# Edge stage of the graph layer: the last batch split in two (with a shifted seam table), and the column joins of the final three batches given to the Vector engine

A Trainium2 kernel in raw Bass, reviewed for correctness before it was run.

## The reference

~~~python
import numpy as np
import jax
import jax.numpy as jnp
def _softmax(x, axis=-1):
    return jax.nn.softmax(x, axis=axis)
def _gelu(x):
    return jax.nn.gelu(x, approximate=True)
def _silu(x):
    return jax.nn.silu(x)
def _sigmoid(x):
    return jax.nn.sigmoid(x)
def _layernorm(x, axis=-1, eps=1e-05):
    m = jnp.mean(x, axis=axis, keepdims=True)
    v = jnp.var(x, axis=axis, keepdims=True)
    return (x - m) / jnp.sqrt(v + eps)
def _scatter_add(tgt, idx, src, axis=0):
    return tgt.at[idx].add(src)
def _segment_sum(src, seg, n):
    return jax.ops.segment_sum(src, seg, n)
kernel_name = 'mk_gnn_preln_d1_gnn_r8_7d2c9c'
def setup_inputs(seed: int=0):
    np.random.seed(seed)
    _w = jnp.asarray
    def _rec_inputs():
        import jax
        import jax.numpy as jnp
        _gk = jax.random.key(seed)
        x = -0.000202 + 1 * jax.random.normal(jax.random.fold_in(_gk, 1), (6250, 128), jnp.float32)
        src = jax.random.randint(jax.random.fold_in(_gk, 2), (100000,), 0, 6250, jnp.int32)
        dst = jnp.minimum((6250 * jax.random.uniform(jax.random.fold_in(_gk, 3), (100000,)) ** 2.0).astype(jnp.int32), 49999)
        _o = jnp.argsort(dst, stable=True)
        src = src[_o]
        dst = dst[_o]
        edge_type_8 = jax.random.randint(jax.random.fold_in(_gk, 12), (100000,), 0, 8, jnp.int32)
        node_type_8 = jax.random.randint(jax.random.fold_in(_gk, 13), (6250,), 0, 8, jnp.int32)
        return (x, src, dst, edge_type_8, node_type_8)
    x, src, dst, edge_type_8, node_type_8 = _rec_inputs()
    def _L0_gnn_setup():
        import jax, jax.numpy as jnp
        import numpy as np
        N = 6250
        E = 50000
        HID = 128
        H = 8
        HS = HID // H
        TN = 8
        R = 8
        L = 2
        OUT = 128
        EPS = 1e-05
        SQRT_D = float(np.sqrt(HS))
        def typed_linear(x, types, W):
            out = jnp.zeros((x.shape[0], W.shape[-1]), x.dtype)
            for t in range(W.shape[0]):
                out = out + jnp.where((types == t)[:, None], x @ W[t], 0.0)
            return out
        def rel_apply(h, etype, W):
            out = jnp.zeros_like(h)
            for r in range(W.shape[1]):
                out = out + jnp.where((etype == r)[:, None, None], jnp.einsum('ehi,hio->eho', h, W[:, r]), 0.0)
            return out
        def gt_layer(x, src, dst, ntype, etype, Wk, Wq, Wv, Wa, pri, Watt, Wmsg, skip, g, b):
            n = x.shape[0]
            k = typed_linear(x, ntype, Wk).reshape(n, H, HS)
            q = typed_linear(x, ntype, Wq).reshape(n, H, HS)
            v = typed_linear(x, ntype, Wv).reshape(n, H, HS)
            k_j, q_i, v_j = (k[src], q[dst], v[src])
            kw = rel_apply(k_j, etype, Watt)
            a = (kw * q_i).sum(-1) * pri[:, etype].T / SQRT_D
            amax = jax.ops.segment_max(a, dst, num_segments=n)
            ex = jnp.exp(a - amax[dst])
            den = jax.ops.segment_sum(ex, dst, num_segments=n)
            alpha = ex / (den[dst] + 1e-16)
            m = rel_apply(v_j, etype, Wmsg)
            agg = jax.ops.segment_sum(alpha[..., None] * m, dst, num_segments=n)
            out = jax.nn.silu(typed_linear(agg.reshape(n, HID), ntype, Wa))
            al = jax.nn.sigmoid(skip[ntype])[:, None]
            out = out * al + x * (1.0 - al)
            mu = out.mean(-1, keepdims=True)
            var = ((out - mu) ** 2).mean(-1, keepdims=True)
            return (out - mu) / jnp.sqrt(var + EPS) * g + b
        key = jax.random.key(seed)
        ks = jax.random.split(key, 12)
        s = 1.0 / np.sqrt(HID)
        sh = 1.0 / np.sqrt(HS)
        return {'x': jax.random.normal(ks[0], (N, HID), jnp.float32), 'edge_index': jax.random.randint(ks[1], (2, E), 0, N, dtype=jnp.int32), 'ntype': jax.random.randint(ks[2], (N,), 0, TN, dtype=jnp.int32), 'etype': jax.random.randint(ks[3], (E,), 0, R, dtype=jnp.int32), 'Wk': jax.random.normal(ks[4], (L, TN, HID, HID), jnp.float32) * s, 'Wq': jax.random.normal(ks[5], (L, TN, HID, HID), jnp.float32) * s, 'Wv': jax.random.normal(ks[6], (L, TN, HID, HID), jnp.float32) * s, 'Wa': jax.random.normal(ks[7], (L, TN, HID, HID), jnp.float32) * s, 'pri': jnp.ones((L, H, R), jnp.float32), 'Watt': jax.random.normal(ks[8], (L, H, R, HS, HS), jnp.float32) * sh, 'Wmsg': jax.random.normal(ks[9], (L, H, R, HS, HS), jnp.float32) * sh, 'skip': jnp.ones((L, TN), jnp.float32), 'ln_g': jnp.ones((L, HID), jnp.float32), 'ln_b': jnp.zeros((L, HID), jnp.float32), 'Wff': jax.random.normal(ks[10], (HID, OUT), jnp.float32) * s, 'bff': jnp.zeros((OUT,), jnp.float32)}
    _L0_gnn_all = _L0_gnn_setup()
    _L0_gnn_in = {k: v for k, v in _L0_gnn_all.items() if k in ('Wk', 'Wq', 'Wv', 'Wa', 'pri', 'Watt', 'Wmsg', 'skip', 'ln_g', 'ln_b', 'Wff', 'bff')}
    del _L0_gnn_all
    return {'x': x, 'src': src, 'dst': dst, 'edge_type_8': edge_type_8, 'node_type_8': node_type_8, 'L0_gnn_Wk': _L0_gnn_in['Wk'], 'L0_gnn_Wq': _L0_gnn_in['Wq'], 'L0_gnn_Wv': _L0_gnn_in['Wv'], 'L0_gnn_Wa': _L0_gnn_in['Wa'], 'L0_gnn_pri': _L0_gnn_in['pri'], 'L0_gnn_Watt': _L0_gnn_in['Watt'], 'L0_gnn_Wmsg': _L0_gnn_in['Wmsg'], 'L0_gnn_skip': _L0_gnn_in['skip'], 'L0_gnn_ln_g': _L0_gnn_in['ln_g'], 'L0_gnn_ln_b': _L0_gnn_in['ln_b'], 'L0_gnn_Wff': _L0_gnn_in['Wff'], 'L0_gnn_bff': _L0_gnn_in['bff']}
def reference(x, src, dst, edge_type_8, node_type_8, L0_gnn_Wk, L0_gnn_Wq, L0_gnn_Wv, L0_gnn_Wa, L0_gnn_pri, L0_gnn_Watt, L0_gnn_Wmsg, L0_gnn_skip, L0_gnn_ln_g, L0_gnn_ln_b, L0_gnn_Wff, L0_gnn_bff):
    import jax
    import jax.numpy as jnp
    def _L0_gnn_ref(x, edge_index, ntype, etype, Wk, Wq, Wv, Wa, pri, Watt, Wmsg, skip, ln_g, ln_b, Wff, bff):
        import jax, jax.numpy as jnp
        import numpy as np
        N = 6250
        E = 50000
        HID = 128
        H = 8
        HS = HID // H
        TN = 8
        R = 8
        L = 2
        OUT = 128
        EPS = 1e-05
        SQRT_D = float(np.sqrt(HS))
        def typed_linear(x, types, W):
            out = jnp.zeros((x.shape[0], W.shape[-1]), x.dtype)
            for t in range(W.shape[0]):
                out = out + jnp.where((types == t)[:, None], x @ W[t], 0.0)
            return out
        def rel_apply(h, etype, W):
            out = jnp.zeros_like(h)
            for r in range(W.shape[1]):
                out = out + jnp.where((etype == r)[:, None, None], jnp.einsum('ehi,hio->eho', h, W[:, r]), 0.0)
            return out
        def gt_layer(x, src, dst, ntype, etype, Wk, Wq, Wv, Wa, pri, Watt, Wmsg, skip, g, b):
            n = x.shape[0]
            k = typed_linear(x, ntype, Wk).reshape(n, H, HS)
            q = typed_linear(x, ntype, Wq).reshape(n, H, HS)
            v = typed_linear(x, ntype, Wv).reshape(n, H, HS)
            k_j, q_i, v_j = (k[src], q[dst], v[src])
            kw = rel_apply(k_j, etype, Watt)
            a = (kw * q_i).sum(-1) * pri[:, etype].T / SQRT_D
            amax = jax.ops.segment_max(a, dst, num_segments=n)
            ex = jnp.exp(a - amax[dst])
            den = jax.ops.segment_sum(ex, dst, num_segments=n)
            alpha = ex / (den[dst] + 1e-16)
            m = rel_apply(v_j, etype, Wmsg)
            agg = jax.ops.segment_sum(alpha[..., None] * m, dst, num_segments=n)
            out = jax.nn.silu(typed_linear(agg.reshape(n, HID), ntype, Wa))
            al = jax.nn.sigmoid(skip[ntype])[:, None]
            out = out * al + x * (1.0 - al)
            mu = out.mean(-1, keepdims=True)
            var = ((out - mu) ** 2).mean(-1, keepdims=True)
            return (out - mu) / jnp.sqrt(var + EPS) * g + b
        src, dst = (edge_index[0], edge_index[1])
        emb = x
        for l in range(L):
            emb = gt_layer(emb, src, dst, ntype, etype, Wk[l], Wq[l], Wv[l], Wa[l], pri[l], Watt[l], Wmsg[l], skip[l], ln_g[l], ln_b[l])
        return emb @ Wff + bff
    edge_index = jnp.stack([src, dst])
    h = jnp.maximum(_layernorm(x, axis=-1), 0.0)
    x = x + _L0_gnn_ref(h, edge_index, node_type_8, edge_type_8, L0_gnn_Wk, L0_gnn_Wq, L0_gnn_Wv, L0_gnn_Wa, L0_gnn_pri, L0_gnn_Watt, L0_gnn_Wmsg, L0_gnn_skip, L0_gnn_ln_g, L0_gnn_ln_b, L0_gnn_Wff, L0_gnn_bff)
    return x
_drawn_inputs = setup_inputs
def setup_inputs(seed=0):
    import zlib
    import numpy as np
    out = dict(_drawn_inputs(seed))
    spreads = {'L0_gnn_pri': (1.0, 0.2),
     'L0_gnn_skip': (1.0, 0.2),
     'L0_gnn_ln_g': (1.0, 0.2),
     'L0_gnn_ln_b': (0.0, 0.1),
     'L0_gnn_bff': (0.0, 0.1)}
    factors = {}
    for name, (base, spread) in spreads.items():
        noise = np.random.default_rng([zlib.crc32(name.encode()), seed]).standard_normal(out[name].shape)
        drawn = base * np.exp(spread * noise) if base else spread * noise
        out[name] = jnp.asarray(drawn.astype(out[name].dtype))
    for name, factor in factors.items():
        out[name] = (out[name] * factor).astype(out[name].dtype)
    return out
~~~

## The kernel before

This version passed the check below.

Parts that the change does not touch are left out, as marked.

~~~python
import concourse.bass as bass
from concourse import mybir
from contextlib import ExitStack
F32 = mybir.dt.float32
BF16 = mybir.dt.bfloat16
I32 = mybir.dt.int32
ALU = mybir.AluOpType
ACT = mybir.ActivationFunctionType
AX = mybir.AxisListType
P = 128
N = 6250
E = 100000
D = 128
H = 8
HS = D // H
TN = 8
R = 8
L = 2
NT = 50
NP = NT * P
TT = N // P + TN
AWAY = 1e6
G = 14
GH = G * H
B = 56
U = 3
T = B * G
EP = T * P
Q = 112
K7 = T // Q
W = K7 * P
NB = 16
BIG = 1e30
EPS = 1e-5
NOWHERE = 200
# ... lines 36 to 44 left out
def constants(nc, sb, sem, weights):
# ... lines 46 to 63 left out
    with nc.sbuf_tensor("iota_i", [P, P], I32) as iota_i, nc.Block() as block:
        @block.gpsimd
        def _(pool):
            g = nc.gpsimd
            g.memset(c["ones"][:, :], 1.0).then_inc(made, 1)
            g.iota(iota_i[:, :], [[1, P]], base=0, channel_multiplier=0).then_inc(made, 1)
            g.iota(c["number_i"][:, :], [[0, 1]], base=0, channel_multiplier=1).then_inc(made, 1)
# ... lines 71 to 86 left out
        def _(dve):
            dve.wait_ge(made, 9)
            nc.vector.tensor_copy(c["number"][:, :], c["number_i"][:, :]).then_inc(copied, 1)
            nc.vector.tensor_copy(c["row"][:, :], iota_i[:, :]).then_inc(copied, 1)
            nc.vector.tensor_copy(c["type_iota"][:, :], iota_i[:, 0:TN]).then_inc(copied, 1)
            nc.vector.tensor_reduce(c["head_of_row"][:, :],
                                    c["ident"][0:GH, 0:GH].rearrange("p (g h) -> p h g", h=H),
                                    axis=AX.X, op=ALU.add).then_inc(copied, 1)
    return c
def load_linears(engine, c, weights, l):
# ... lines 97 to 101 left out
def edge_lists(nc, c, sem, x, ntype, dst, src, etype, edge_dst, edge_key, unsorted, tab, scratch, weights):
    full = E // W
    rest = E - full * W
    EVEN = 96
    s = Signals(sem, "lists")
    with ExitStack() as st:
        sb = lambda n, sh, d=F32: st.enter_context(nc.sbuf_tensor(n, sh, d))
        pb = lambda n, sh: st.enter_context(nc.psum_tensor(n, sh, F32))
# ... lines 110 to 126 left out
        with nc.Block() as block:
# ... lines 128 to 234 left out
            def _(pe):
# ... lines 236 to 240 left out
                t.matmul(ps_before[:, 0:TN * NT], c["before"][:, :], kinds, start=True, stop=True)
                t.matmul(ps_all[:, 0:TN * NT], c["ones"][:, :], kinds, start=True, stop=True).then_inc(s["pe"], 1)
                pe.wait_ge(s["ready"], 3)
                for i in range(NT):
# ... lines 245 to 270 left out
def edge_sort(nc, c, sem, edge_dst, edge_key, unsorted, slots):
    s = Signals(sem, "sort")
    C1, C2 = 10, 6
    with ExitStack() as st:
        sb = lambda n, sh, d=F32: st.enter_context(nc.sbuf_tensor(f"s_{n}", sh, d))
# ... lines 276 to 281 left out
        ps = st.enter_context(nc.psum_tensor("s_ps", [P, P], F32))
        ps1 = st.enter_context(nc.psum_tensor("s_ps1", [P, 1], F32))
# ... lines 284 to 289 left out
        with nc.Block() as block:
# ... lines 291 to 303 left out
            def _(dve):
# ... lines 305 to 313 left out
                with where_unsorted(dve):
# ... lines 315 to 320 left out
                    with dve.Fori(0, T) as t:
# ... lines 322 to 333 left out
                        then(v.tensor_copy(number[:, bass.ds(t, 1)], rank[:, :]))
                        then(v.tensor_tensor(total[:, :], total[:, :], held[:, :], ALU.add), wait=False)
                    then = chain(4 + T * C1)
                    dve.wait_ge(s["loaded"], 48)
# ... lines 338 to 353 left out
            def _(pe):
                with where_unsorted(pe):
                    with pe.Fori(0, T) as t:
                        pe.wait_ge(s["dv"], t * C1 + 7)
                        nc.tensor.matmul(ps[:, :], c["ones"][:, :], diag[:, :], start=True, stop=True).then_inc(s["pe"], 1)
                    pe.wait_ge(s["dv"], 4 + T * C1 + 1)
                    nc.tensor.matmul(ps1[:, :], c["before"][:, :], run[:, NT - 1:NT], start=True, stop=True).then_inc(s["pe"], 1)
            @block.gpsimd
            def _(pool):
# ... lines 363 to 366 left out
                with where_unsorted(pool):
                    pool.wait_ge(s["slots"], 16)
                    ready()
                    with pool.Fori(0, T) as t:
# ... lines 371 to 374 left out
                        ready()
                        g.indirect_dma_start(out=slots[:, :], out_offset=at(idx), in_=total[:, :], in_offset=None).then_inc(s["put"], 16)
                        pool.wait_ge(s["put"], (t + 1) * 16)
                        ready()
# ... lines 379 to 394 left out
def edge_tables(nc, c, sem, x, edge_dst, edge_key, tab, scratch):
    s = Signals(sem, "tables")
    with ExitStack() as st:
        sb = lambda n, sh, d=F32: st.enter_context(nc.sbuf_tensor(n, sh, d))
# ... lines 399 to 406 left out
        HOTS = 4
        ROUNDS = B // HOTS
        AHEAD = 10
# ... lines 410 to 419 left out
        ps_t = [st.enter_context(nc.psum_tensor(f"e_ps_t{u}", [P, K7 + 1, P], F32)) for u in range(2)]
        ps_h = st.enter_context(nc.psum_tensor("e_ps_h", [P, NT], F32))
        ps_s = st.enter_context(nc.psum_tensor("e_ps_s", [P, 256], F32))
        ps_slot = st.enter_context(nc.psum_tensor("e_ps_slot", [P, 512], F32))
        LOADS = 2
        TL = TT // LOADS
        x_in = [s[f"x_in{n}"] for n in range(LOADS)]
        tiles_of = lambda a: a.rearrange("p (q k) -> p k q", k=K7)
        with nc.Block() as block:
            @block.sync
            def _(sp):
# ... lines 431 to 435 left out
                with nc.allow_non_contiguous_dma(reason="a few words, once"):
                    sp.dma_start(w0_d[:, 0:K7], w0_i[0:Q:2, :]).then_inc(s["stored"], 16)
                    sp.dma_start(w0_d[:, K7:G], w0_i[1:Q:2, :]).then_inc(s["stored"], 16)
                    sp.dma_start(w0_d[:, G:NB], w0_i[0:Q:2, 0:NB - G]).then_inc(s["stored"], 16)
                sp.dma_start(scratch["new"].rearrange("(p w) -> p w", w=K7), new_f[:, :]).then_inc(s["stored"], 16)
                sp.dma_start(scratch["pas"].rearrange("(p w) -> p w", w=K7), pas_f[:, :]).then_inc(s["stored"], 16)
# ... lines 442 to 543 left out
            def _(act):
                act.wait_ge(s["pe"], 3)
                nc.scalar.activation(tiles_of(lo_t[:, :]), ps_t[1][:, 0:K7, 0:Q], ACT.Copy).then_inc(s["lows"], 1)
                act.wait_ge(s["rank_ps"], 1)
                nc.scalar.activation(tiles_of(tab["rank"][:, :]), ps_t[1][:, 0:K7, 0:Q], ACT.Copy).then_inc(s["rank_t"], 1)
            @block.tensor
            def _(pe):
# ... lines 551 to 574 left out
                t.matmul(ps_s[:, 64:64 + NT], c["before"][:, :], has[:, :], start=True, stop=True)
                t.matmul(ps_s[:, 128:128 + NT], c["ones"][:, :], has[:, :], start=True, stop=True).then_inc(s["pe"], 1)
                pe.wait_ge(s["slots"], 2)
                for i in range(NT):
# ... lines 579 to 595 left out
FLAG_STEPS = (10, 20, 30, 40)
def node_stage(nc, c, s, own, spent, l, tab, scratch, acc, weights, out):
    first, last = l == 0, l == L
    KV, NQ, AG = 3, 3, 8
    ABOUT = 4
    GROUPS = -(-NT // ABOUT)
    HALF_R = R * 2 * HS
# ... lines 603 to 607 left out
    with ExitStack() as st:
        sb = lambda n, sh, d=F32: st.enter_context(nc.sbuf_tensor(f"n{l}_{n}", sh, d))
        pb = lambda n, sh: st.enter_context(nc.psum_tensor(f"n{l}_{n}", sh, F32))
# ... lines 611 to 646 left out
        with nc.Block(no_gpsimd_drain=True) as block:
            @block.sync
            def _(sp):
# ... lines 650 to 652 left out
                if not first:
                    a_d = scratch["agg"].rearrange("(p t) d -> p t d", t=NT)
                    for k in range(GROUPS):
                        n = min(ABOUT, NT - k * ABOUT)
                        sp.wait_ge(s["agg_a" if k % 2 else "agg_v"], k // 2 + 1)
                        load(a_d[:, k * ABOUT:k * ABOUT + n, :], agg[:, k * ABOUT:k * ABOUT + n, :], s["agg_out"])
                if last:
# ... lines 660 to 665 left out
            def _(dve):
# ... lines 667 to 693 left out
                def weights_of(i):
# ... lines 695 to 697 left out
                    if i >= 3:
                        dve.wait_ge(s["qkv"], i - 2)
                    v.tensor_copy(w_of[i % 3][:, :, :], w_all[:, bass.ds(k, 1), :, :].rearrange("p o a d -> p (o a) d")).then_inc(s["w_of"], 1)
                def linear_of(i):
                    k = kind(i, True)
                    if i == 0:
                        dve.wait_ge(c["w_in"], 16 * (3 + 4 * min(l, L - 1) + l // L))
                    if i >= 3:
                        dve.wait_ge(s["lin"], i - 2)
                    v.tensor_copy(wa[i % 3][:, :], wa_all[:, bass.ds(k, 1), :].rearrange("p o d -> p (o d)")).then_inc(s["wa_of"], 1)
                def residual(i):
                    v.tensor_tensor(h[:, i, :], h[:, i, :], gain_in[:, :], ALU.mult).then_inc(s["h_gain"], 1)
# ... lines 710 to 722 left out
                def statistics(i):
# ... lines 724 to 726 left out
                    if i >= 2:
                        dve.wait_ge(s["mean_var"], i - 1)
                    v.bn_stats(stats[u][:, :], xr[:, i, 0:D] if first else h[:, i, :]).then_inc(s["stats"], 1)
                def moments(i):
                    dve.wait_ge(s["stats"], i + 1)
# ... lines 732 to 744 left out
                def normalise(i):
                    dve.wait_ge(s["rstd"], i // 4 + 1)
                    v.tensor_scalar(h[:, i, :], h[:, i, :], mean_var[:, i, 0:1], rstd[:, i:i + 1],
                                    ALU.subtract, ALU.mult).then_inc(s["norm"], 1)
                def flags(k):
                    part = slice(k * B // 4, (k + 1) * B // 4)
                    of, ranks = tab["seam"][:, part, :], tab["ranks"][:, part, :]
                    v.memset(of[:, :, 0:P + 1:P], 0.0).then_inc(s["flag_ends"], 1)
                    v.tensor_tensor(of[:, :, 1:P], ranks[:, :, 1:P], ranks[:, :, 0:P - 1], ALU.subtract).then_inc(s["flag_steps"], 1)
                    dve.wait_ge(s["flag_steps"], k + 1)
                    v.tensor_scalar(of[:, :, 1:P], of[:, :, 1:P], -BIG, None, ALU.mult).then_inc(s["flag_ends"], 1)
                def rows_out(i, q):
                    if q == 2:
# ... lines 758 to 806 left out
            def _(act):
                a = nc.scalar
                if not first:
                    for k in range(1, GROUPS, 2):
                        n = min(ABOUT, NT - k * ABOUT)
                        act.wait_ge(s["sums_t"], k + 1)
                        a.activation(agg[:, k * ABOUT:k * ABOUT + n, :].rearrange("p g d -> p (g d)"), wide[:, k % 4, 0:n * D], ACT.Copy).then_inc(s["agg_a"], 1)
                    a.activation(gates[:, :], skip[:, :], ACT.Sigmoid).then_inc(s["gates"], 1)
                def sums_turned(i):
                    act.wait_ge(s["ag_ps"], i + 1)
                    if i >= 2:
                        act.wait_ge(s["lin"], i - 1)
                    a.activation(ag_t[i % 2][:, :], ps_ag[:, 0:P], ACT.Copy).then_inc(s["ag_t"], 1)
                def silu(i):
                    act.wait_ge(s["lin"], i + 1)
# ... lines 822 to 828 left out
                def normed(i):
                    act.wait_ge(s["off"], i // 4 + 1)
                    a.activation(h[:, i, :], xr[:, i, 0:D], ACT.Relu, bias=off[:, i:i + 1], scale=rstd[:, i:i + 1]).then_inc(s["norm"], 1)
                def rows_turned(i):
                    act.wait_ge(s["turn"], i + 1)
                    if i >= 2:
                        act.wait_ge(s["y_ps" if last else "qkv"], i - 1)
                    if first:
                        ins = a.activation(ht[i % 2][:, :], ps_turn[:, 0:P], ACT.Copy)
# ... lines 838 to 840 left out
                def rows_out(i, q):
# ... lines 842 to 845 left out
                    a.activation(kv[i % KV][:, :, :, q * 32:(q + 1) * 32].rearrange("p r a f -> p a r f"),
                                 wide[:, q, :].rearrange("p (a r f) -> p a r f", a=2, r=R), ACT.Copy).then_inc(s["kv_a"], 1)
                def projected(i):
                    act.wait_ge(s["qkv"], i + 1)
                    if i >= 2:
                        act.wait_ge(s["rel"], i - 1)
                    a.activation(kv_t[i % 2][:, :, :], pairs(ps_out), ACT.Copy).then_inc(s["kv_t"], 1)
                def queries_out(i):
                    if i >= NQ:
                        act.wait_ge(q_put[i % NQ], count(q_put, i, i // NQ))
                    act.wait_ge(s["qkv"], i + 1)
                    a.activation(q_sb[i % NQ][:, :], ps_out[:, 2 * P:3 * P], ACT.Copy).then_inc(s["q_sb"], 1)
                def step(i):
                    if real(i) and not last:
# ... lines 860 to 876 left out
            def _(pe):
                t = nc.tensor
                if not first:
                    for k in range(GROUPS):
                        if k >= 4:
                            pe.wait_ge(s["agg_a" if k % 2 else "agg_v"], k // 2 - 1)
                        for g in range(min(ABOUT, NT - k * ABOUT)):
                            at = (k * ABOUT + g) * P
# ... lines 885 to 948 left out
            def _(pool):
# ... lines 950 to 979 left out
                        else:
                            put_kv(i)
                    if real(i + 1) and not last:
                        put_q(i + 1)
                over(step)
                for u in range(NQ):
                    pool.wait_ge(q_put[u], count(q_put, u, len(range(u, TT, NQ))))
                if not last:
                    for u in range(KV):
                        pool.wait_ge(kv_put[u], count(kv_put, u, len(range(u, TT, KV))))
FOUR = 4
BANKS = 3
EDGE_TILES = -(-E // P)
SIZES = (G,) * (B - 1) + (EDGE_TILES - (B - 1) * G,)
BATCHES = len(SIZES)
FIRST = tuple(sum(SIZES[:b]) for b in range(BATCHES + 1))
FOURS = tuple(tuple(range(g, min(g + FOUR, n)) for g in range(0, n, FOUR)) for n in SIZES)
GROUP = tuple(sum(len(fours) for fours in FOURS[:b]) for b in range(BATCHES + 1))
UNTIL = tuple(FIRST[b] + four[-1] + 1 for b in range(BATCHES) for four in FOURS[b])
def edge_stage(nc, c, s, rows_in, spent, l, tab, scratch, acc, weights):
    q_in = [s[f"q_in{u}"] for u in range(2)]
    ranks_in = [s[f"ranks_in{u}"] for u in range(2)]
    EARLY = 8
    with ExitStack() as st:
        sb = lambda n, sh, d=F32: st.enter_context(nc.sbuf_tensor(f"g{l}_{n}", sh, d))
        pb = lambda n, sh: st.enter_context(nc.psum_tensor(f"g{l}_{n}", sh, F32))
        rows = [sb(f"rows{j}", [P, G, 2 * D]) for j in range(U)]
        qw = [sb(f"qw{u}", [P, G, D]) for u in range(2)]
        rank_row = sb("rank_row", [P, G * P], BF16)
        hot_t = [sb(f"hot_t{u}", [P, G, P]) for u in range(2)]
        hot = [sb(f"hot{u}", [P, G, P]) for u in range(2)]
        score = sb("score", [P, G, H])
        top, shifted, exp_t, total, alpha = (sb(n, [GH, P]) for n in ("top", "shifted", "exp_t", "total", "alpha"))
        ends = sb("ends", [GH, 4, G])
        tops, sums_of = sb("tops", [H, T + 1]), sb("sums_of", [H, T + 1])
        before, joint, coeff, add = (sb(n, [H, G]) for n in ("before", "joint", "coeff", "add"))
        below, grown, part, share = (sb(n, [H, 2, G]) for n in ("below", "grown", "part", "share"))
        whole = sb("whole", [H, G])
        same = sb("same", [GH, P + 1], BF16)
        scale = [sb(f"scale{u}", [P, 2, G]) for u in range(2)]
        gained = [sb(f"gained{u}", [P, FOUR]) for u in range(BANKS)]
        ps_q = [pb(f"ps_q{u}", [P, FOUR, D]) for u in range(BANKS)]
        ps_sum = [pb(f"ps_sum{u}", [P, FOUR, P]) for u in range(BANKS)]
        ps_a, ps_b = pb("ps_a", [P, 512]), pb("ps_b", [P, 512])
        score_t, ends_ps = ps_a[0:GH, 0:P], ps_a[0:H, P:P + 4 * G]
        fwd, upto, number_ps = ps_a[0:GH, 2 * P:3 * P], ps_a[0:GH, 3 * P:4 * P], ps_a[:, 2 * P - 1:2 * P]
        inverse = fwd
        alpha_ps, scale_ps, row_ps = ps_b[:, 0:GH], ps_b[:, P:P + 2 * G], ps_b[:, 2 * P:3 * P]
        first_top, last_top, first_sum, last_sum = (ends_ps[:, n * G:(n + 1) * G] for n in range(4))
        def over(body, more):
            for b in range(BATCHES + more):
                body(b)
        def in_flight(b):
            return tuple(b - n if 0 <= b - n < BATCHES else None for n in range(3))
        def loaded(b, late):
            return 16 * sum(max(n - EARLY, 0) if late else min(n, EARLY) for n in SIZES[b % U:b + 1:U])
        def windows(engine, regs, b, g):
            if g == 0:
                at, n = FIRST[b] // G * NB, SIZES[b]
                engine.reg_load(regs[0:n], tab["w0"][0:1, at:at + n])
            return engine.snap(regs[g], min_val=0, max_val=N)
        with nc.Block(no_gpsimd_drain=True) as block:
            @block.sync
            def _(sp):
                spent.clear(sp)
                regs = [sp.alloc_register(f"sp_window{l}_{k}") for k in range(G)]
                def ranks(b):
                    of = scratch["rank16"][FIRST[b] * P:FIRST[b + 1] * P].rearrange("(o w) -> o w", o=1)
                    sp.dma_start(rank_row[:, 0:SIZES[b] * P], of.to_broadcast([P, SIZES[b] * P])).then_inc(ranks_in[b % 2], 16)
                def batch(b):
                    if b >= 2:
                        sp.wait_ge(s["spread"], GROUP[b - 1])
                    for g in range(SIZES[b]):
                        w = windows(sp, regs, b, g)
                        sp.dma_start(qw[b % 2][:, g, :], scratch["q"][bass.ds(w, P), :]).then_inc(q_in[b % 2], 16)
                    if b + 1 < BATCHES:
                        sp.wait_ge(s["hot_t"], b + 1)
# ... lines 1057 to 1062 left out
            def _(pool):
                g_ = nc.gpsimd
                def batch(b):
                    for g in range(SIZES[b]):
                        if g % FOUR == 0 and b >= U:
                            pool.wait_ge(s["sums"], GROUP[b - U] + g // FOUR + 1)
                        at = FIRST[b] + g
                        g_.indirect_dma_start(out=rows[b % U][:, g, :], out_offset=None, in_=scratch["kv"][:, :],
                                              in_offset=bass.IndirectOffsetOnAxis(ap=tab["key"][:, at:at + 1], axis=0)).then_inc(rows_in[2 * (b % U) + (g >= EARLY)], 16)
                over(batch, 0)
            @block.vector
            def _(dve):
                v = nc.vector
                def one_hot(b):
                    n = SIZES[b]
                    dve.wait_ge(ranks_in[b % 2], 16 * (b // 2 + 1))
                    if b >= 2:
                        dve.wait_ge(s["spread"], GROUP[b - 1])
                    v.tensor_tensor(hot_t[b % 2][:, 0:n, :].rearrange("p g e -> p (g e)"), rank_row[:, 0:n * P], number_ps.to_broadcast([P, n * P]),
                                    ALU.is_equal).then_inc(s["hot_t"], 1)
                def one_hot_by_edge(b):
                    at, n = FIRST[b], SIZES[b]
                    if b >= 1:
                        dve.wait_ge(s["scale_sb"], b)
                    if b >= 2:
                        dve.wait_ge(s["sums"], GROUP[b - 1])
                    v.tensor_tensor(hot[b % 2][:, 0:n, :], tab["rank"][:, at:at + n].rearrange("p (g o) -> p g o", o=1).to_broadcast([P, n, P]),
                                    row_ps.rearrange("p (o r) -> p o r", o=1).to_broadcast([P, n, P]), ALU.is_equal).then_inc(s["hot"], 1)
                def products(b, k):
# ... lines 1092 to 1096 left out
                    half = rows[b % U][:, four[0]:four[-1] + 1, 0:D]
                    dve.wait_ge(s["spread"], GROUP[b] + k + 1)
                    v.tensor_tensor(half, half, ps_q[(GROUP[b] + k) % BANKS][:, 0:len(four), :], ALU.mult).then_inc(s["prod"], 1)
                def scores(b):
                    n = SIZES[b]
                    dve.wait_ge(s["prod"], GROUP[b + 1])
                    v.reduce_sum(score[:, 0:n, :], rows[b % U][:, 0:n, 0:D].rearrange("p g (h d) -> p g h d", h=H),
                                 axis=AX.X).then_inc(s["score"], 1)
                def of_tiles(a, rows_):
                    return c["tile_mask"][0:rows_, :].rearrange("p (o g) -> p o g", o=1).to_broadcast([rows_, 2, G]), \
                        a[0:rows_, 0:P:P - 1].rearrange("p (a o) -> p a o", o=1).to_broadcast([rows_, 2, G])
                def own_maxima(b):
                    m = SIZES[b] * H
                    dve.wait_ge(s["score_t"], b + 1)
                    v.tensor_tensor_scan(fwd[0:m, :], tab["seam"][0:m, b, 0:P], score_t[0:m, :], -BIG, ALU.add, ALU.max).then_inc(s["chain"], 1)
                    dve.wait_ge(s["chain"], b * CHAIN + 1)
                    v.tensor_tensor_scan(top[0:m, ::-1], tab["seam"][0:m, b, 1:P + 1][:, ::-1], fwd[0:m, ::-1], -BIG, ALU.add, ALU.max).then_inc(s["chain"], 1)
                    dve.wait_ge(s["chain"], b * CHAIN + 2)
                    v.tensor_tensor(shifted[0:m, :], score_t[0:m, :], top[0:m, :], ALU.subtract).then_inc(s["shifted"], 1)
                    mask, two = of_tiles(top, m)
                    v.tensor_tensor(ends[0:m, 0:2, :], mask, two, ALU.mult).then_inc(s["ends"], 1)
                def own_shares(b):
                    m = SIZES[b] * H
                    dve.wait_ge(s["exp_t"], b + 1)
                    dve.wait_ge(s["flags"], b + 1)
                    v.tensor_tensor_scan(upto[0:m, :], same[0:m, 0:P], exp_t[0:m, :], 0.0, ALU.mult, ALU.add).then_inc(s["chain"], 1)
                    dve.wait_ge(s["chain"], b * CHAIN + 3)
                    v.tensor_tensor_scan(total[0:m, ::-1], tab["seam"][0:m, b, 1:P + 1][:, ::-1], upto[0:m, ::-1], -BIG, ALU.add, ALU.max).then_inc(s["chain"], 1)
                    dve.wait_ge(s["chain"], b * CHAIN + 4)
                    mask, two = of_tiles(total, m)
                    v.tensor_tensor(ends[0:m, 2:4, :], mask, two, ALU.mult).then_inc(s["ends"], 1)
                    v.reciprocal(inverse[0:m, :], total[0:m, :]).then_inc(s["chain"], 1)
                    dve.wait_ge(s["chain"], b * CHAIN + 5)
                    v.tensor_tensor(alpha[0:m, :], exp_t[0:m, :], inverse[0:m, :], ALU.mult).then_inc(s["alpha"], 1)
                def joined_tops(b):
                    at, n = FIRST[b], SIZES[b]
                    dve.wait_ge(s["ends_ps"], b + 1)
                    v.tensor_tensor_scan(tops[:, at + 1:at + 1 + n], tab["pass"][:, at:at + n], last_top[:, 0:n],
                                         tops[:, at:at + 1], ALU.add, ALU.max).then_inc(s["chain"], 1)
                    dve.wait_ge(s["chain"], b * CHAIN + 6)
                    v.tensor_tensor(before[:, 0:n], tops[:, at:at + n], tab["new"][:, at:at + n], ALU.add).then_inc(s["chain"], 1)
                    dve.wait_ge(s["chain"], b * CHAIN + 7)
                    v.tensor_tensor(joint[:, 0:n], before[:, 0:n], first_top[:, 0:n], ALU.max).then_inc(s["chain"], 1)
                    dve.wait_ge(s["chain"], b * CHAIN + 8)
                    v.tensor_tensor(below[:, 1, 0:n], first_top[:, 0:n], joint[:, 0:n], ALU.subtract).then_inc(s["below"], 1)
                    v.tensor_tensor(below[:, 0, 0:n], before[:, 0:n], joint[:, 0:n], ALU.subtract).then_inc(s["below"], 1)
                def joined_sums(b):
                    at, n = FIRST[b], SIZES[b]
                    dve.wait_ge(s["grown"], b + 1)
                    v.scalar_tensor_tensor(out=coeff[:, 0:n], in0=tab["pass"][:, at:at + n], scalar=0.0, in1=grown[:, 0, 0:n], op0=ALU.is_equal, op1=ALU.mult).then_inc(s["chain"], 1)
                    v.scalar_tensor_tensor(out=add[:, 0:n], in0=tab["pass"][:, at:at + n], scalar=0.0, in1=grown[:, 1, 0:n], op0=ALU.is_lt, op1=ALU.max).then_inc(s["chain"], 1)
                    v.tensor_tensor(part[:, 1, 0:n], grown[:, 1, 0:n], first_sum[:, 0:n], ALU.mult).then_inc(s["chain"], 1)
                    dve.wait_ge(s["chain"], b * CHAIN + 10)
# ... lines 1150 to 1158 left out
                    v.reciprocal(whole[:, 0:n], whole[:, 0:n]).then_inc(s["chain"], 1)
                    dve.wait_ge(s["chain"], b * CHAIN + 16)
                    v.tensor_tensor(share[:, :, 0:n], part[:, :, 0:n], whole[:, 0:n].rearrange("p (o g) -> p o g", o=1).to_broadcast([H, 2, n]),
                                    ALU.mult).then_inc(s["share"], 1)
                def gains(b, k):
                    four, q = FOURS[b][k], GROUP[b] + k
                    dve.wait_ge(s["scale_sb"], b + 1)
                    dve.wait_ge(s["sums"], q + 1)
                    if q >= BANKS:
                        dve.wait_ge(s["joined"], UNTIL[q - BANKS])
                    v.tensor_tensor(gained[q % BANKS][:, 0:len(four)], ps_sum[q % BANKS][:, 0:len(four), 0], scale[b % 2][:, 1, four[0]:four[-1] + 1],
                                    ALU.mult).then_inc(s["gained"], 1)
                def messages(b):
                    n = SIZES[b]
                    dve.wait_ge(s["alpha_ps"], b + 1)
                    half = rows[b % U][:, 0:n, D:2 * D].rearrange("p g (h d) -> p g h d", h=H)
                    v.tensor_tensor(half, half, alpha_ps[:, 0:n * H].rearrange("p (g h o) -> p g h o", h=H, o=1).to_broadcast([P, n, H, HS]),
                                    ALU.mult).then_inc(s["message"], 1)
                def step(b):
                    new, mid, old = in_flight(b)
                    has = lambda batch, k: batch is not None and k < len(FOURS[batch])
                    if has(new, 0):
                        products(new, 0)
                    if mid is not None:
                        one_hot_by_edge(mid)
                        own_maxima(mid)
                    if has(old, 0):
                        gains(old, 0)
                    if has(new, 1):
                        products(new, 1)
                    if b + 1 < BATCHES:
                        one_hot(b + 1)
                    if mid is not None:
                        own_shares(mid)
                    if has(old, 1):
                        gains(old, 1)
                    if mid is not None:
                        joined_tops(mid)
                        messages(mid)
                        joined_sums(mid)
                    if has(new, 2):
                        products(new, 2)
                    if has(new, 3):
                        products(new, 3)
                    if has(old, 2):
                        gains(old, 2)
                    if new is not None:
                        scores(new)
                    if has(old, 3):
                        gains(old, 3)
                v.memset(acc[:, :], 0.0).then_inc(s["zeroed"], 1)
                v.memset(tops[:, 0:1], -BIG).then_inc(s["zeroed"], 1)
                v.memset(sums_of[:, 0:1], 0.0).then_inc(s["zeroed"], 1)
                v.tensor_copy(number_ps, c["number"][:, :]).then_inc(s["zeroed"], 1)
                v.tensor_copy(row_ps, c["row"][:, :]).then_inc(s["zeroed"], 1)
                dve.wait_ge(s["zeroed"], 5)
                one_hot(0)
                over(step, 2)
            @block.scalar
            def _(act):
                a = nc.scalar
                regs = [act.alloc_register(f"act_window{l}_{k}") for k in range(G)]
                def means(b, k):
                    q = GROUP[b] + k
                    for n, g in enumerate(FOURS[b][k]):
                        w, tile = windows(act, regs, b, g), FIRST[b] + g
                        if n == 0:
                            act.wait_ge(s["gained"], q + 1)
                        if tile == 0:
                            act.wait_ge(s["zeroed"], 5)
                        else:
                            act.wait_ge(s["copied"], tile)
                        a.activation(acc[:, bass.ds(w + 1, P - 1)], ps_sum[q % BANKS][:, n, 1:P], ACT.Copy).then_inc(s["copied"], 1)
                        if tile > 0:
                            act.wait_ge(s["joined"], tile)
                        at = acc[:, bass.ds(w, 1)]
                        a.activation(at, at, ACT.Identity, scale=scale[b % 2][:, 0, g:g + 1], bias=gained[q % BANKS][:, n:n + 1]).then_inc(s["joined"], 1)
                def flags(b):
                    m = SIZES[b] * H
                    if b >= 1:
                        act.wait_ge(s["alpha"], b)
                    a.activation(same[0:m, :], tab["seam"][0:m, b, :], ACT.Relu, bias=c["ones"][0:m, 0:1]).then_inc(s["flags"], 1)
                def step(b):
                    new, mid, old = in_flight(b)
                    has = lambda batch, k: batch is not None and k < len(FOURS[batch])
                    if mid is not None:
                        act.wait_ge(s["shifted"], mid + 1)
                        a.activation(exp_t[0:SIZES[mid] * H, :], shifted[0:SIZES[mid] * H, :], ACT.Exp).then_inc(s["exp_t"], 1)
                    if has(old, 0):
                        means(old, 0)
                    if has(old, 1):
                        means(old, 1)
                    if mid is not None:
                        act.wait_ge(s["below"], 2 * mid + 2)
                        a.activation(grown[:, :, 0:SIZES[mid]], below[:, :, 0:SIZES[mid]], ACT.Exp).then_inc(s["grown"], 1)
                    if has(old, 2):
                        means(old, 2)
                    if mid is not None:
                        act.wait_ge(s["scale_ps"], mid + 1)
                        a.activation(scale[mid % 2][:, :, 0:SIZES[mid]], scale_ps[:, 0:2 * SIZES[mid]].rearrange("p (a g) -> p a g", a=2), ACT.Copy).then_inc(s["scale_sb"], 1)
                    if has(old, 3):
                        means(old, 3)
                    if new is not None:
                        flags(new)
                over(step, 2)
                act.wait_ge(s["joined"], EDGE_TILES)
            @block.tensor
            def _(pe):
                t = nc.tensor
                def sums(b, k):
# ... lines 1269 to 1272 left out
                    if q >= BANKS:
                        pe.wait_ge(s["joined"], UNTIL[q - BANKS])
                    for n, g in enumerate(FOURS[b][k]):
                        ins = t.matmul(ps_sum[q % BANKS][:, n, :], rows[b % U][:, g, D:2 * D], hot[b % 2][:, g, :], start=True, stop=True)
                    ins.then_inc(s["sums"], 1)
                def spread(b, k):
                    q = GROUP[b] + k
                    if k == 0:
                        pe.wait_ge(q_in[b % 2], 16 * sum(SIZES[b % 2:b + 1:2]))
                        pe.wait_ge(s["hot_t"], b + 1)
                    if q >= BANKS:
                        pe.wait_ge(s["prod"], q - BANKS + 1)
                    for n, g in enumerate(FOURS[b][k]):
                        ins = t.matmul(ps_q[q % BANKS][:, n, :], hot_t[b % 2][:, g, :], qw[b % 2][:, g, :], start=True, stop=True)
                    ins.then_inc(s["spread"], 1)
                def step(b):
# ... lines 1289 to 1292 left out
                    if mid is not None:
                        m = SIZES[mid] * H
                        pe.wait_ge(s["score"], mid + 1)
                        t.transpose(score_t[0:m, :], score[:, 0:SIZES[mid], :].rearrange("p g h -> p (g h)"), c["ident"][:, :]).then_inc(s["score_t"], 1)
                    if has(new, 1):
                        spread(new, 1)
# ... lines 1299 to 1315 left out
                    if mid is not None:
                        pe.wait_ge(s["share"], mid + 1)
                        t.matmul(scale_ps[:, 0:2 * SIZES[mid]], c["head_of_feature"][:, :], share[:, :, 0:SIZES[mid]], start=True, stop=True).then_inc(s["scale_ps"], 1)
                over(step, 2)
CHAIN = 16
def gnn(nc: bass.Bass, x, src, dst, edge_type_8, node_type_8, Wk, Wq, Wv, Wa, pri, Watt, Wmsg, skip, ln_g, ln_b,
# ... lines 1322 to 1324 left out
    dram = lambda n, sh, d=F32: nc.dram_tensor(n, sh, d, kind="Internal").ap()
# ... lines 1326 to 1329 left out
    with ExitStack() as st:
        sb = lambda n, s, d=F32: st.enter_context(nc.sbuf_tensor(n, s, d))
        sem = lambda n: st.enter_context(nc.semaphore(n))
# ... lines 1333 to 1342 left out
        tab["x"] = early.enter_context(nc.sbuf_tensor("node_x", [P, TT, D], F32))
        tab["ranks"] = early.enter_context(nc.sbuf_tensor("tile_ranks", [GH, B, P], BF16))
        places = ExitStack()
        tab["row_b"] = places.enter_context(nc.sbuf_tensor("row_b", [P, P], BF16))
        tab["at_place"] = places.enter_context(nc.sbuf_tensor("at_place", [P, NT, P], BF16))
        tab["in_tile"] = places.enter_context(nc.sbuf_tensor("in_tile", [P, NT, TT], BF16))
# ... lines 1349 to 1363 left out
_INS = ["x", "src", "dst", "edge_type_8", "node_type_8"] + ["L0_gnn_" + n for n in (
    "Wk", "Wq", "Wv", "Wa", "pri", "Watt", "Wmsg", "skip", "ln_g", "ln_b", "Wff", "bff")]
def kernel(**inputs):
# ... lines 1367 to 1371 left out
    for name in _INS:
        a = _np.ascontiguousarray(inputs[name])
        arrays[f"in_{name}"] = a
        args.append(nc.dram_tensor(f"in_{name}", a.shape, mybir.dt.from_np(a.dtype), kind="ExternalInput").ap())
    out = nc.dram_tensor("out_nodes", (N, D), F32, kind="ExternalOutput").ap()
# ... lines 1377 to 1380 left out
~~~

## The change

The end of the edge stage is a serial tail in which the Scalar engine both copies each tile's sums into `acc` and joins the shared column. The change splits the 12-tile last batch into 8 and 4 tiles, so the final pass through the pipeline is shorter. For the last `TAIL` batches the Vector engine does the joins with one `scalar_tensor_tensor` each, while the Scalar engine only copies. The four-tile batch begins at row 64 of the seam table, so its rows are copied to `last_seam`, which starts at partition 0.

~~~diff
--- before.py
+++ after.py
@@ -988,10 +988,12 @@
                     for u in range(KV):
                         pool.wait_ge(kv_put[u], count(kv_put, u, len(range(u, TT, KV))))
 FOUR = 4
 BANKS = 3
+TAIL = 3
 EDGE_TILES = -(-E // P)
-SIZES = (G,) * (B - 1) + (EDGE_TILES - (B - 1) * G,)
+LAST = 4
+SIZES = (G,) * (B - 1) + (EDGE_TILES - (B - 1) * G - LAST, LAST)
 BATCHES = len(SIZES)
 FIRST = tuple(sum(SIZES[:b]) for b in range(BATCHES + 1))
 FOURS = tuple(tuple(range(g, min(g + FOUR, n)) for g in range(0, n, FOUR)) for n in SIZES)
 GROUP = tuple(sum(len(fours) for fours in FOURS[:b]) for b in range(BATCHES + 1))
@@ -1015,8 +1017,9 @@
         before, joint, coeff, add = (sb(n, [H, G]) for n in ("before", "joint", "coeff", "add"))
         below, grown, part, share = (sb(n, [H, 2, G]) for n in ("below", "grown", "part", "share"))
         whole = sb("whole", [H, G])
         same = sb("same", [GH, P + 1], BF16)
+        last_seam = sb("last_seam", [LAST * H, P + 1], BF16)
         scale = [sb(f"scale{u}", [P, 2, G]) for u in range(2)]
         gained = [sb(f"gained{u}", [P, FOUR]) for u in range(BANKS)]
         ps_q = [pb(f"ps_q{u}", [P, FOUR, D]) for u in range(BANKS)]
         ps_sum = [pb(f"ps_sum{u}", [P, FOUR, P]) for u in range(BANKS)]
@@ -1032,11 +1035,14 @@
         def in_flight(b):
             return tuple(b - n if 0 <= b - n < BATCHES else None for n in range(3))
         def loaded(b, late):
             return 16 * sum(max(n - EARLY, 0) if late else min(n, EARLY) for n in SIZES[b % U:b + 1:U])
+        def seam_of(b):
+            m, first = SIZES[b] * H, FIRST[b] % G * H
+            return last_seam if first else tab["seam"][0:m, FIRST[b] // G, :]
         def windows(engine, regs, b, g):
             if g == 0:
-                at, n = FIRST[b] // G * NB, SIZES[b]
+                at, n = FIRST[b] // G * NB + FIRST[b] % G, SIZES[b]
                 engine.reg_load(regs[0:n], tab["w0"][0:1, at:at + n])
             return engine.snap(regs[g], min_val=0, max_val=N)
         with nc.Block(no_gpsimd_drain=True) as block:
             @block.sync
@@ -1072,8 +1078,9 @@
                 over(batch, 0)
             @block.vector
             def _(dve):
                 v = nc.vector
+                regs = [dve.alloc_register(f"dve_window{l}_{k}") for k in range(G)]
                 def one_hot(b):
                     n = SIZES[b]
                     dve.wait_ge(ranks_in[b % 2], 16 * (b // 2 + 1))
                     if b >= 2:
@@ -1107,11 +1114,14 @@
                         a[0:rows_, 0:P:P - 1].rearrange("p (a o) -> p a o", o=1).to_broadcast([rows_, 2, G])
                 def own_maxima(b):
                     m = SIZES[b] * H
                     dve.wait_ge(s["score_t"], b + 1)
-                    v.tensor_tensor_scan(fwd[0:m, :], tab["seam"][0:m, b, 0:P], score_t[0:m, :], -BIG, ALU.add, ALU.max).then_inc(s["chain"], 1)
+                    seam = seam_of(b)
+                    if FIRST[b] % G:
+                        dve.wait_ge(s["last_seam"], 1)
+                    v.tensor_tensor_scan(fwd[0:m, :], seam[:, 0:P], score_t[0:m, :], -BIG, ALU.add, ALU.max).then_inc(s["chain"], 1)
                     dve.wait_ge(s["chain"], b * CHAIN + 1)
-                    v.tensor_tensor_scan(top[0:m, ::-1], tab["seam"][0:m, b, 1:P + 1][:, ::-1], fwd[0:m, ::-1], -BIG, ALU.add, ALU.max).then_inc(s["chain"], 1)
+                    v.tensor_tensor_scan(top[0:m, ::-1], seam[:, 1:P + 1][:, ::-1], fwd[0:m, ::-1], -BIG, ALU.add, ALU.max).then_inc(s["chain"], 1)
                     dve.wait_ge(s["chain"], b * CHAIN + 2)
                     v.tensor_tensor(shifted[0:m, :], score_t[0:m, :], top[0:m, :], ALU.subtract).then_inc(s["shifted"], 1)
                     mask, two = of_tiles(top, m)
                     v.tensor_tensor(ends[0:m, 0:2, :], mask, two, ALU.mult).then_inc(s["ends"], 1)
@@ -1120,9 +1130,9 @@
                     dve.wait_ge(s["exp_t"], b + 1)
                     dve.wait_ge(s["flags"], b + 1)
                     v.tensor_tensor_scan(upto[0:m, :], same[0:m, 0:P], exp_t[0:m, :], 0.0, ALU.mult, ALU.add).then_inc(s["chain"], 1)
                     dve.wait_ge(s["chain"], b * CHAIN + 3)
-                    v.tensor_tensor_scan(total[0:m, ::-1], tab["seam"][0:m, b, 1:P + 1][:, ::-1], upto[0:m, ::-1], -BIG, ALU.add, ALU.max).then_inc(s["chain"], 1)
+                    v.tensor_tensor_scan(total[0:m, ::-1], seam_of(b)[:, 1:P + 1][:, ::-1], upto[0:m, ::-1], -BIG, ALU.add, ALU.max).then_inc(s["chain"], 1)
                     dve.wait_ge(s["chain"], b * CHAIN + 4)
                     mask, two = of_tiles(total, m)
                     v.tensor_tensor(ends[0:m, 2:4, :], mask, two, ALU.mult).then_inc(s["ends"], 1)
                     v.reciprocal(inverse[0:m, :], total[0:m, :]).then_inc(s["chain"], 1)
@@ -1167,8 +1177,18 @@
                     if q >= BANKS:
                         dve.wait_ge(s["joined"], UNTIL[q - BANKS])
                     v.tensor_tensor(gained[q % BANKS][:, 0:len(four)], ps_sum[q % BANKS][:, 0:len(four), 0], scale[b % 2][:, 1, four[0]:four[-1] + 1],
                                     ALU.mult).then_inc(s["gained"], 1)
+                def joins(b, k):
+                    q = GROUP[b] + k
+                    for n, g in enumerate(FOURS[b][k]):
+                        w, tile = windows(dve, regs, b, g), FIRST[b] + g
+                        dve.wait_ge(s["gained"], q + 1)
+                        dve.wait_ge(s["copied"], tile + 1)
+                        dve.wait_ge(s["joined"], tile)
+                        at = acc[:, bass.ds(w, 1)]
+                        v.scalar_tensor_tensor(out=at, in0=at, scalar=scale[b % 2][:, 0, g:g + 1], in1=gained[q % BANKS][:, n:n + 1],
+                                               op0=ALU.mult, op1=ALU.add).then_inc(s["joined"], 1)
                 def messages(b):
                     n = SIZES[b]
                     dve.wait_ge(s["alpha_ps"], b + 1)
                     half = rows[b % U][:, 0:n, D:2 * D].rearrange("p g (h d) -> p g h d", h=H)
@@ -1191,8 +1211,10 @@
                     if mid is not None:
                         own_shares(mid)
                     if has(old, 1):
                         gains(old, 1)
+                        if old >= BATCHES - TAIL:
+                            joins(old, 0)
                     if mid is not None:
                         joined_tops(mid)
                         messages(mid)
                         joined_sums(mid)
@@ -1201,12 +1223,18 @@
                     if has(new, 3):
                         products(new, 3)
                     if has(old, 2):
                         gains(old, 2)
+                        if old >= BATCHES - TAIL:
+                            joins(old, 1)
                     if new is not None:
                         scores(new)
                     if has(old, 3):
                         gains(old, 3)
+                        if old >= BATCHES - TAIL:
+                            joins(old, 2)
+                    if old is not None and old >= BATCHES - TAIL:
+                        joins(old, len(FOURS[old]) - 1)
                 v.memset(acc[:, :], 0.0).then_inc(s["zeroed"], 1)
                 v.memset(tops[:, 0:1], -BIG).then_inc(s["zeroed"], 1)
                 v.memset(sums_of[:, 0:1], 0.0).then_inc(s["zeroed"], 1)
                 v.tensor_copy(number_ps, c["number"][:, :]).then_inc(s["zeroed"], 1)
@@ -1228,17 +1256,22 @@
                             act.wait_ge(s["zeroed"], 5)
                         else:
                             act.wait_ge(s["copied"], tile)
                         a.activation(acc[:, bass.ds(w + 1, P - 1)], ps_sum[q % BANKS][:, n, 1:P], ACT.Copy).then_inc(s["copied"], 1)
+                        if b >= BATCHES - TAIL:
+                            continue
                         if tile > 0:
                             act.wait_ge(s["joined"], tile)
                         at = acc[:, bass.ds(w, 1)]
                         a.activation(at, at, ACT.Identity, scale=scale[b % 2][:, 0, g:g + 1], bias=gained[q % BANKS][:, n:n + 1]).then_inc(s["joined"], 1)
                 def flags(b):
-                    m = SIZES[b] * H
+                    m, first = SIZES[b] * H, FIRST[b] % G * H
                     if b >= 1:
                         act.wait_ge(s["alpha"], b)
-                    a.activation(same[0:m, :], tab["seam"][0:m, b, :], ACT.Relu, bias=c["ones"][0:m, 0:1]).then_inc(s["flags"], 1)
+                    of_batch = tab["seam"][first:first + m, FIRST[b] // G, :]
+                    if first:
+                        a.activation(last_seam[:, :], of_batch, ACT.Copy).then_inc(s["last_seam"], 1)
+                    a.activation(same[0:m, :], of_batch, ACT.Relu, bias=c["ones"][first:first + m, 0:1]).then_inc(s["flags"], 1)
                 def step(b):
                     new, mid, old = in_flight(b)
                     has = lambda batch, k: batch is not None and k < len(FOURS[batch])
                     if mid is not None:
~~~

## The check

The check is the build for the chip, then a run in the instruction-level simulator with its race detector on. The run must end, and the outputs must be finite and agree with the reference within bounds. The ways it can end:

A. it passes
B. a data race: two accesses to the same memory (SBUF, PSUM or DRAM) that nothing orders, a PSUM bank conflict among them
C. a semaphore race: a wait that different increments can meet, or an increment or clear that is not ordered with a wait and can change what the wait sees
D. deadlock or hang: instructions wait on each other for ever, whether the build finds the cycle, the simulator stops, or the run times out
E. NaN or inf turns up in an output or on the way
F. wrong values: finite, but they differ from the reference by more than the check allows
G. a read of memory that was never written or still holds another tile's data, or an access out of bounds
H. the build refuses the kernel: no space, an operand or instruction that the hardware rules do not allow, or a check of the builder such as low-precision accumulation
I. the chip stops the program with an error

## The review, before the run

Numbers first. `EDGE_TILES` is 782, so `SIZES` is 55 batches of 14, then 8, then 4. `BATCHES` is 57, with `FIRST[54..57]` = 756, 770, 778, 782 and `GROUP[54..57]` = 216, 220, 222, 223. The tail is batches 54 to 56.

**`joined`, now raised by two engines.** The Scalar engine raises it for tiles 0 to 755 and then takes `continue`. The Vector engine raises it for 756 to 781. Its first join waits `dve.wait_ge(s["joined"], tile)` with 756, which needs every Scalar increment, so the two sets are totally ordered. The total is 756 + 26 = 782, which meets the final `act.wait_ge(s["joined"], EDGE_TILES)`.

**Every group joined once.** Batch 54 gets joins 0, 1, 2 after gains 1, 2, 3, then `len(FOURS[old]) - 1` = 3. Batch 55 gets 0, then 1. Batch 56 gets 0 only. Join 0 always comes first, so `windows` loads the registers at `g == 0`.

**`acc` across engines.** Copy t writes columns w_t+1 to w_t+127; join t touches w_t. Edges are sorted, so w never falls. A later copy therefore lies strictly right of an earlier join. An earlier or equal copy is ordered by `dve.wait_ge(s["copied"], tile + 1)`. Join after join on one engine waits on `joined`. The Trainium skill's VectorE page says the pipeline drain alone does not make such a read safe.

**`ps_sum` reuse.** PE waits for `UNTIL[q - BANKS]` in `joined`. A Vector join has already waited for its tile's copy, so `joined` still implies that the bank has been read. `gains` finishes its read before the Scalar copy starts, through `gained`.

**`gained` reuse.** Gains 219 waits for 760, supplied by joins(54,0) earlier on the same engine. Gains 220, 221 and 222 wait for 764, 768 and 770, all supplied in step 56.

**`scale` reuse.** This is the new hazard: the Vector engine reads `scale[0]` for batch 54 while the Scalar engine later writes it for batch 56. That write waits on `scale_ps`, which waits on `share` of batch 56. The share comes after joins(55,0), whose first wait on `joined` is for 770. All reads for batch 54 are complete by then. `scale[1]` of batch 55 is not rewritten.

**Deadlock.** In step 56, joins(54,0) needs means(54,0), which sits behind only `exp_t` of batch 55. Joins(54,1) needs means(54,1), before `grown`. Joins(54,2) needs means behind `grown`, and joined_tops(55) has supplied `below`. Joins(54,3) needs means behind `scale_sb`, and the share has been issued. PE's sums 219 waits for 760, which depends on sums 217 and nothing later. Steps 57 and 58 follow the same pattern.

**Seam.** For batch 56, `first` is 64 and m is 32, so rows 64:96 of 112 are read, starting on a quadrant boundary. `bias=c["ones"][first:first + m, 0:1]` matches the input rows. `last_seam` is fully written, [32, 129], and guarded by `dve.wait_ge(s["last_seam"], 1)`. It is written once and copied from bf16 to bf16, so it is exact. Batch 55 reads rows 0:64 at column 55.

**Windows.** The index is 55*16+8 = 888 for n = 4, inside row 55 and on tile 778.

**Counts that follow `SIZES`.** `loaded`, `q_in` and the `rows` waits are computed from the tuple. Short batches add nothing to the late `rows_in` semaphores. The `tops` chain is indexed by tile, so the extra batch boundary does not alter it.

**Numerics and operands.** The join is `acc*scale + gained`, the same as the old Identity. All three operands start at partition 0, which satisfies the same-quadrant rule on the skill's VectorE page.

**Least trusted.** The fourteen extra Vector registers per layer, one more semaphore and 258 bytes of SBUF depend on budgets in parts left out. The sync and Scalar engines already carry the same register pattern. Next is the dynamic-address sharing of `acc`. The old Scalar code already put join t after copy t with no wait on `copied` between them, which points to a detector that uses actual addresses.

A 0.80, B 0.06, C 0.03, D 0.02, E 0.01, F 0.03, G 0.01, H 0.04, I 0.00

Forecast: A.

## The result

The version passed the check. It also gave the right result on a Trainium2 chip.

## Which parts matter

Each of these was run through the same check:

- the change without its part at lines 1111 to 1124 (from `v.tensor_tensor_scan(fwd[0:m, :], tab["seam"][0:m, b, 0:P], score_t[0:`) of the kernel before: was refused by the build ("IndexError: index 56 for dimension 1 is out of range [0, 56) for [112, 56, 129]. Note bass does not support negative indexing. /   line 1241, in _: over(step, 2) /   line 1034, in over: body(b)")
- the change without its part at lines 1232 to 1240 (from `if tile > 0:`) of the kernel before: was refused by the build ("IndexError: index 56 for dimension 1 is out of range [0, 56) for [112, 56, 129]. Note bass does not support negative indexing. /   line 1291, in _: over(step, 2) /   line 1034, in over: body(b)")

## Why

The pass covers the whole kernel, and the two runs with a part left out settle one point only. Both were refused because index 56 is out of range for `[112, 56, 129]`. `SIZES` now has 57 entries, while the seam table still has 56 columns. The batch number can no longer serve as the column number. `seam_of` and `flags` use `FIRST[b] // G` for the column and `FIRST[b] % G * H` for the first row. Batch 56 begins at tile 778, which gives column 55 and row 64.

The second left-out part also held the `continue`. Its build stopped at the seam index, so a run in which both engines join the same tiles was never reached. The points below rest on reading the code and on the pass.

**The shared count.** The Scalar engine raises `joined` for tiles 0 to 755. The Vector engine raises it for 756 to 781, each join after `dve.wait_ge(s["joined"], tile)`. The first of these waits needs all 756 Scalar increments, so the two engines never raise the count side by side. The total is 782, which the final `act.wait_ge(s["joined"], EDGE_TILES)` asks for. Without the `continue`, by the code, the shared column would be scaled and added to twice and the count would overshoot (not run).

**The shared buffer.** A copy writes from `w + 1` on, and a join touches `w`. The join waits `dve.wait_ge(s["copied"], tile + 1)`, so its own copy and every earlier one have finished. Later copies lie to the right as long as `w` never falls. With `tile` in place of `tile + 1`, the join of a tile could run beside that tile's copy; the columns differ, but `joined` would no longer imply that the `ps_sum` bank had been read (not run).

**The place of each join in the Vector program.** `gains(54, 3)` is group 219 and waits for `joined` at `UNTIL[216]`, which is 760. Only `joins(54, 0)` supplies 757 to 760. In `step` it stands after `gains(old, 1)`, hence before `gains(old, 3)`. Had all four joins been placed after the last `gains`, the wait for 760 would stand first and its only supplier behind it on the same engine, so the engine would wait for ever (not run). The groups after that need 764, 768 and 770, and all of these come from joins of batch 54, issued earlier.

**Reuse of `scale`.** The Vector engine now reads `scale[0]` in the joins of batch 54, and the Scalar engine writes it again for batch 56. That write waits for `scale_ps`, which waits for `share` of batch 56. The share follows `joins(55, 0)` in the Vector program, and the first wait on `joined` there is for 770. All joins of batch 54 are then finished.

**`last_seam`.** It is written in full from rows 64 to 95, and `own_maxima` waits `dve.wait_ge(s["last_seam"], 1)` before the first scan reads it. The Relu takes its bias from the same rows as its input.

The evidence does not show whether the scans would have accepted rows 64 to 95 directly, without the copy. It does not show how close the register, semaphore and SBUF budgets are. That `w` never falls rests on the sort and the tables, whose bodies are mostly left out. No timing is shown, so whether the tail became shorter is open.

## On a chip

The Trainium skill's page "VectorE: DVE Perf Modes" says that on the chip a Vector instruction's read of what the one just before it wrote can be stale without a semaphore. Here every join waits on `joined` before it reads `acc`, as the code shows, and the chip run gave the right result.

## The review in hindsight

The forecast was right. The step that decided it was the count over the two engines: "The Vector engine raises it for 756 to 781. Its first join waits `dve.wait_ge(s["joined"], tile)` with 756, which needs every Scalar increment". This closed the semaphore race and fixed the total.

The second deciding step was placing the joins against the waits of `gains`, with 760, 764, 768 and 770 worked out. The third was the new hazard on `scale`, traced through `share` to the wait for 770. The seam index was checked with numbers too, and that is the one point which the left-out runs confirm.

One statement was firmer than its ground: "Edges are sorted, so w never falls." What makes the windows monotone sits in tables whose code is mostly left out, so this was an assumption; the pass is consistent with it. The "least trusted" budgets, registers, a semaphore and SBUF, caused no refusal.

## What to carry to other kernels

When a batch is split, look for every table that is indexed by the batch number: here the scans (through `seam_of`) and `flags` had to turn batch 56 into column 55 and row 64, and leaving out either part made the build refuse. The offset in `windows` is a further such place; by the code, without it the index stays in range and batch 56 would load the windows of tiles 770 to 773 (not run). When work moves from one engine to another, recount the semaphore that both raise and find the wait that puts all increments of the first engine before the first of the second. Then look in the new engine's own program for a wait that needs the moved work, and check that the work stands before it.
